# A change to a kernel

A Trainium2 kernel in raw Bass. Each change is traced through the code before it is run; then its result is given, and at the end why.

## The inputs

From the reference program:

~~~python
kernel_name = 'mk_adj_ffn_d1_adj_r2_8a59fe'
~~~

The reference program's inputs, by name, type and shape:

~~~text
x: float32 [8, 2048, 128]
adj: float32 [2048, 2048]
L0_gnn_W: float32 [128, 128]
L0_ffn_router_w: float32 [8, 128]
L0_ffn_w1: float32 [8, 128, 128]
L0_ffn_b1: float32 [8, 128]
L0_ffn_w2: float32 [8, 128, 128]
L0_ffn_b2: float32 [8, 128]
~~~

## The kernel

This version passes the check below. Parts that the changes do not touch are left out, as marked.

~~~python
import concourse.bass as bass
from concourse import mybir
from contextlib import ExitStack
FP32 = mybir.dt.float32
FP32R = mybir.dt.float32r
ALU = mybir.AluOpType
ACT = mybir.ActivationFunctionType
AX = mybir.AxisListType
P = 128
class Plan:
    pass
def wait(eng, semaphore, n):
# ... lines 13 to 16 left out
def gnn_moe_kernel(nc, x, adj, gnn_w, router_w, w1, b1, w2, b2, out):
    B, N, D = x.shape
    E = router_w.shape[0]
    MB = N // P
    CW = 512
    Q = CW // P
    U = 2 * MB
    v = Plan()
    v.x, v.adj, v.gnn_w, v.router_w, v.w1, v.b1, v.w2, v.b2, v.out = x, adj, gnn_w, router_w, w1, b1, w2, b2, out
    v.B, v.N, v.D, v.E, v.MB, v.CW, v.Q, v.U = B, N, D, E, MB, CW, Q, U
# ... lines 27 to 29 left out
    v.z_dram = nc.dram_tensor("z_scratch", (U, P, 2, CW), FP32, kind="Internal").ap()
    v.c_dram = nc.dram_tensor("c_scratch", (U, 3 * E, CW), FP32, kind="Internal").ap()
    v.res_dram = nc.dram_tensor("res_scratch", (U, P, CW), FP32, kind="Internal").ap()
# ... lines 33 to 35 left out
    with ctx:
# ... lines 37 to 47 left out
        def sem(name):
            return ctx.enter_context(nc.semaphore(name))
# ... lines 50 to 58 left out
        v.d_inv = sb("d_inv", [P, MB], FP32)
        v.d_out = sb("d_out", [P, MB], FP32)
# ... lines 61 to 99 left out
        v.x_var = sb("x_var", [P, U, Q], FP32, at)
        v.x_rstd = sb("x_rstd", [P, U, Q], FP32, at)
# ... lines 102 to 115 left out
        T = v.T = 4 * Q
# ... lines 117 to 154 left out
        R = v.R = 4
# ... lines 156 to 188 left out
def project_program(nc, sem, v):
    Q, CW, MB = v.Q, v.CW, v.MB
    ps_x, ps_p = v.banks[4], v.banks[5]
    pr = Plan()
# ... lines 193 to 195 left out
    pr.x_mv_done = x_mv_done = sem("x_mv_done")
# ... lines 197 to 199 left out
    pr.xt_turned = xt_turned = sem("xt_turned")
    pr.xt_copied = xt_copied = sem("xt_copied")
    hw_done = sem("hw_done")
    hw_kept = sem("hw_kept")
    pr.hw_scaled = hw_scaled = sem("hw_scaled")
    y1_made = sem("y1_made")
    y1_hi_done = sem("y1_hi_done")
    pr.y1_lo_done = y1_lo_done = sem("y1_lo_done")
# ... lines 208 to 213 left out
    def load(sp, k):
        h, m = place(k)
        free = k - 3 if k < MB else k - 1
        wait(sp, xt_turned, free)
        wait(sp, x_mv_done, free)
        sp.dma_start(v.x_raw[slot(k)][:, :, :], v.x_units[h, m]).then_inc(x_in[slot(k)], 16)
    def average_w(pe):
        pe.matmul(ps_p[:, 0:P], v.mean_of[:, :], v.gnn_w_sb[:, :], start=True, stop=True).then_inc(w_mean_done, 1)
    def centre_w(dve):
        dve.wait_ge(w_mean_done, 1)
        dve.tensor_tensor(out=v.gnn_w_sb[:, :], in0=v.gnn_w_sb[:, :], in1=ps_p[:, 0:P],
                          op=ALU.subtract).then_inc(w_centred, 1)
    def statistics(dve, k):
        raw = v.x_raw[slot(k)]
        dve.wait_ge(x_in[slot(k)], loads_until(k))
        for q in range(Q):
            dve.bn_stats(out=v.x_stats[:, q, :], in_=raw[:, q, :])
        dve.drain()
        for q in range(Q):
            last = dve.bn_aggr(out=v.x_mv[:, q, :], in_=v.x_stats[:, q, :])
        last.then_inc(x_mv_done, 1)
        dve.wait_ge(x_mv_done, k + 1)
        dve.tensor_scalar(v.x_var[:, k, :], v.x_mv[:, :, 1], v.EPS, None, ALU.add).then_inc(x_var_done, 1)
    def invert(pool, ks):
        a, b = ks[0], ks[-1] + 1
        pool.wait_ge(x_var_done, b)
        pool.tensor_tensor(out=v.x_rstd[:, a:b, :].rearrange("p k q -> p (k q)"),
                           in0=v.x_var[:, a:b, :].rearrange("p k q -> p (k q)"), in1=v.neg_half[:, 0:Q * (b - a)],
                           op=ALU.pow).then_inc(x_rstd_done, b - a)
    def scale_kept(pool, k):
        _, m = place(k)
        pool.wait_ge(x_rstd_done, k + 1)
        pool.wait_ge(hw_kept, k + 1)
        hw = v.hw0[:, m, :].rearrange("p (q f) -> p q f", f=P)
        pool.tensor_tensor(out=hw, in0=hw, in1=v.x_rstd[:, k, :, None].to_broadcast([P, Q, P]),
                           op=ALU.mult).then_inc(hw_scaled, 1)
    def scale_by_d(pool, k):
        _, m = place(k)
        pool.wait_ge(x_rstd_done, k + 1)
        pool.tensor_scalar(v.y_scale[:, m, :], v.x_rstd[:, k, :], v.d_inv[:, m:m + 1], None,
                           ALU.mult).then_inc(y_scale_done, 1)
# ... lines 255 to 280 left out
    def scale(dve, k):
# ... lines 282 to 288 left out
        dve.tensor_tensor(out=v.y1_whole[m][:, :].rearrange("p (q f) -> p q f", f=P),
                          in0=ps_p[:, :].rearrange("p (q f) -> p q f", f=P),
                          in1=v.y_scale[:, m, :, None].to_broadcast([P, Q, P]), op=ALU.mult).then_inc(y1_made, 1)
# ... lines 292 to 300 left out
    pr.load, pr.average_w, pr.centre_w, pr.statistics, pr.invert = load, average_w, centre_w, statistics, invert
    pr.scale_kept, pr.scale_by_d, pr.turn_x, pr.copy_x, pr.project = scale_kept, scale_by_d, turn_x, copy_x, project
    pr.keep, pr.scale, pr.high, pr.low = keep, scale, high, low
    return pr
def stage_program(nc, sem, v):
    MB, Q = v.MB, v.Q
    ps_t = [v.banks[2], v.banks[3]]
    st = Plan()
    diag_done = sem("diag_done")
    st.s_turned = s_turned = sem("s_turned")
    st.hi_made = hi_made = sem("hi_made")
    st.lo_made = lo_made = sem("lo_made")
    st.acc_done = sem("acc_done")
    st.stage_out = [sem(f"stage_out{i}") for i in range(2)]
    def column(u):
        return MB - 1 - u
    def n_groups(u):
        return (column(u) + Q - 1) // Q
    st.groups_before = [sum(n_groups(i) for i in range(u)) for u in range(MB + 1)]
    st.ops_before = [u + st.groups_before[u] for u in range(MB + 1)]
    ops_with = [st.ops_before[u] + 2 + g for u in range(MB) for g in range(n_groups(u))]
# ... lines 322 to 326 left out
    def diagonal(dve, u):
        n = column(u)
        dve.wait_ge(v.deg_step, v.deg_steps_until(n))
        b = block(n, n)
        dve.scalar_tensor_tensor(out=v.s_tri[:, b, :], in0=v.ident[:, :], scalar=v.deg_neg[:, n:n + 1],
                                 in1=v.s_tri[:, b, :], op0=ALU.mult, op1=ALU.add).then_inc(diag_done, 1)
# ... lines 333 to 346 left out
        n, G = column(u), st.groups_before[u] + g
        if G >= 2:
            pe.wait_ge(lo_made, ops_with[G - 2])
        for m in range(Q * g, min(Q * g + Q, n)):
            i = m - Q * g
            last = pe.transpose(ps_t[G % 2][:, i * P:(i + 1) * P], v.s_tri[:, block(n, m), :], v.ident[:, :])
        last.then_inc(s_turned, 1)
    def high_group(act, u, g):
        n, G = column(u), st.groups_before[u] + g
        a, b = Q * g, min(Q * g + Q, n)
        act.wait_ge(s_turned, G + 1)
        act.activation(v.stage[u % 2][:, 0, a:b, :].rearrange("p m f -> p (m f)"), ps_t[G % 2][:, 0:(b - a) * P],
                       ACT.Copy).then_inc(hi_made, 1)
    def low_group(dve, u, g):
        n, G = column(u), st.groups_before[u] + g
        a, b = Q * g, min(Q * g + Q, n)
        dve.wait_ge(hi_made, ops_with[G])
        dve.tensor_tensor(out=v.stage[u % 2][:, 1, a:b, :].rearrange("p m f -> p (m f)"),
                          in0=ps_t[G % 2][:, 0:(b - a) * P],
                          in1=v.stage[u % 2][:, 0, a:b, :].rearrange("p m f -> p (m f)").bitcast(FP32),
                          op=ALU.subtract).then_inc(lo_made, 1)
    st.n_groups, st.diagonal, st.high_direct, st.low_direct = n_groups, diagonal, high_direct, low_direct
    st.turn_group, st.high_group, st.low_group = turn_group, high_group, low_group
    return st
def setup_stage(nc, sem, v):
    E, MB, CW, Q = v.E, v.MB, v.CW, v.Q
    low, up, s_tri, ident = v.low, v.up, v.s_tri, v.ident
    low_in = [sem(f"low_in{i}") for i in range(3)]
    up_in = [sem(f"up_in{i}") for i in range(3)]
    consts_made = sem("consts_made")
    turned = sem("turned")
    summed = v.summed = sem("summed")
    relued = v.relued = sem("relued")
    col_added = sem("col_added")
    col_done = sem("col_done")
# ... lines 382 to 387 stand in the diff
    v.small_loads = 3
# ... lines 389 to 395 stand in the diff
    ps_d = v.banks[7]
    def n_groups(j):
        return j // Q + 1
    first_group = [sum(n_groups(j) for j in ROWS[:r]) for r in range(MB + 1)]
    v.all_groups = first_group[MB]
    def until_row(j):
        return first_group[MB - j]
    def part_of(n):
        return [a <= n < b for a, b in PARTS].index(True)
    v.deg_steps_until = lambda n: STEPS * part_of(n) + 5
    v.deg_steps = STEPS * len(PARTS)
    pr = v.pr = project_program(nc, sem, v)
    st = v.st = stage_program(nc, sem, v)
    def jobs(r):
        return range(job_first[r], job_first[r + 1]) if 0 <= r < MB else range(0)
    def row_part(j, a, b):
        if a < 8:
            return s_tri[:, 16 * a + j:16 * (b - 1) + j + 1:16, :]
        return s_tri[:, 16 * j + a - 120:16 * j + b - 120, :]
    def sync(sp):
# ... lines 416 to 429 stand in the diff
        pool.memset(v.mean_of[:, :], 1.0 / P).then_inc(consts_made, 1)
        pool.memset(v.neg_half[:, :], -0.5).then_inc(consts_made, 1)
        pool.memset(v.col_sum[:, MB - 1, :], 0.0).then_inc(consts_made, 1)
        for e in range(E):
            pool.memset(v.rev_iota[:, :, e:e + 1], float(E - e)).then_inc(consts_made, 1)
        pool.wait_ge(consts_made, 5 + E)
        pool.affine_select(out=ident[:, :], in_=ident[:, :], compare_op=ALU.not_equal, fill=1.0,
                           base=0, pattern=[[-1, P]], channel_multiplier=1).then_inc(consts_made, 1)
        def add_columns(j):
            pool.wait_ge(relued, until_row(j))
            wait(pool, col_added, 14 - j)
            for a, b in ((0, min(j, 8)), (8, j)):
                if b > a:
                    into, row = v.col_sum[:, a:b, :], row_part(j, a, b)
                    if j == MB - 2:
                        last = pool.tensor_copy(into, row)
                    else:
                        last = pool.tensor_tensor(out=into, in0=into, in1=row, op=ALU.add)
            last.then_inc(col_added, 1)
        def root(p):
            a, b = PARTS[p]
            pool.wait_ge(deg_step, STEPS * p + 4)
# ... lines 452 to 468 stand in the diff
            act.dma_start(v.rwt_sb[:, :], v.router_w.rearrange("e d -> d e")).then_inc(small_in, 16)
            act.dma_start(v.b1_sb[:, :], v.b1.rearrange("e h -> h e")).then_inc(small_in, 16)
        def relu(r, j, g):
            n = first_group[r] + g
            act.wait_ge(summed, n + 1)
            row = row_part(j, Q * g, min(Q * g + Q, j + 1))
            act.activation(row, row, ACT.Relu, accum_out=v.deg_low[:, j, g:g + 1]).then_inc(relued, 1)
        def y_high(m):
            act.wait_ge(d_ready, part_of(m) + 1)
            act.wait_ge(pr.hw_scaled, MB - m)
            if m < 8:
                act.wait_ge(summed, first_group[10])
            act.activation(v.y0_hi[:, m, :], v.hw0[:, m, :], ACT.Identity,
# ... lines 482 to 496 stand in the diff
                act.wait_ge(pr.x_mv_done, MB)
                st.high_direct(act, 0)
                for g in range(2):
                    st.high_group(act, 0, g)
# ... lines 501 to 507 stand in the diff
        def turn(r, j, g):
            n = first_group[r] + g
            s = SET[r]
            if g == 0:
                same = [i for i in range(r + 1) if SET[i] == s]
                pe.wait_ge(low_in[s], 16 * len(same))
                if j:
                    pe.wait_ge(up_in[s], 16 * len([i for i in same if ROWS[i]]))
            if n >= 3:
                pe.wait_ge(summed, n - 2)
            for k in range(Q * g, min(Q * g + Q, j + 1)):
                src = up[s][:, k, :] if k < j else low[s][:, j * P:(j + 1) * P]
                i = k - Q * g
                last = pe.transpose(ps_a[n % 3][:, i * P:(i + 1) * P], src, ident[:, :])
            last.then_inc(turned, 1)
        def column_sum(k):
            pe.wait_ge(relued, until_row(MB - 1))
            if part_of(k):
                pe.wait_ge(deg_step, STEPS * (part_of(k) - 1) + 2)
            out = ps_d[:, k:k + 1]
            if k < MB - 1:
                last = pe.matmul(out, s_tri[:, block(MB - 1, k), :], v.one_col[:, :], start=True, stop=(k == MB - 2))
            if k <= MB - 3:
                pe.wait_ge(col_added, 14 - k)
# ... lines 532 to 547 stand in the diff
                pr.project(pe, MB - 1)
                for g in range(2):
                    st.turn_group(pe, 0, g)
            if r == 13:
                for g in range(2, 4):
                    st.turn_group(pe, 0, g)
        column_sum(0)
    def vector(dve):
        dve.memset(v.deg_low[:, :, :], 0.0).then_inc(zeroed, 1)
        def add(r, j, g):
            n = first_group[r] + g
            s = SET[r]
            dve.wait_ge(turned, n + 1)
            a, b = Q * g, min(Q * g + Q, j + 1)
            dve.tensor_tensor(out=row_part(j, a, b),
                              in0=ps_a[n % 3][:, 0:(b - a) * P].rearrange("p (a f) -> p a f", f=P),
                              in1=low[s][:, a * P:b * P].rearrange("p (a f) -> p a f", f=P),
                              op=ALU.add).then_inc(summed, 1)
        def degrees(p):
            a, b = PARTS[p]
            first = STEPS * p
            dve.wait_ge(relued, until_row(a))
            dve.tensor_reduce(out=v.deg_row[:, a:b], in_=v.deg_low[:, a:b, :], axis=AX.X, op=ALU.add).then_inc(deg_step, 1)
            dve.wait_ge(deg_step, first + 1)
            dve.wait_ge(col_done, MB - a)
            dve.tensor_tensor(out=v.deg_raw[:, a:b], in0=ps_d[:, a:b], in1=v.deg_row[:, a:b], op=ALU.add).then_inc(deg_step, 1)
            dve.wait_ge(deg_step, first + 2)
            dve.tensor_scalar(v.deg_none[:, a:b], v.deg_raw[:, a:b], 0.0, None, ALU.is_le).then_inc(deg_step, 1)
            dve.wait_ge(deg_step, first + 3)
            dve.scalar_tensor_tensor(out=v.deg_safe[:, a:b], in0=v.deg_raw[:, a:b], scalar=0.5, in1=v.deg_none[:, a:b],
# ... lines 578 to 603 stand in the diff
                    st.low_group(dve, 0, g)
            if r == 13:
                for g in range(2, 4):
# ... lines 607 to 615 stand in the diff
    stage.sync, stage.gpsimd, stage.tensor, stage.scalar, stage.vector = sync, gpsimd, tensor, scalar, vector
    return stage
def graph_stage(nc, sem, v):
    B, E, MB, CW, Q, U, T = v.B, v.E, v.MB, v.CW, v.Q, v.U, v.T
    ident, pr, st = v.ident, v.pr, v.st
    acc = [v.banks[0], v.banks[1]]
    ps_c, ps_z, ps_r = v.banks[4], v.banks[6], v.banks[7]
    acc_done = st.acc_done
    stage_in = [sem(f"stage_in{i}") for i in range(2)]
    evicted = sem("evicted")
    x_res_in = sem("x_res_in")
    x1_done = sem("x1_done")
    mv_done = sem("mv_done")
    var_done = sem("var_done")
    rstd_done = sem("rstd_done")
    z_done = sem("z_done")
    res_done = sem("res_done")
    zt_done = sem("zt_done")
    z_t_done = sem("z_t_done")
    z_hi_done = sem("z_hi_done")
    z_lo_done = sem("z_lo_done")
    logits_done = sem("logits_done")
    logits_copied = sem("logits_copied")
    route_step = sem("route_step")
    shift_done = sem("shift_done")
    exp_done = sem("exp_done")
    gate_done = sem("gate_done")
    gate_turned = sem("gate_turned")
    gate_copied = sem("gate_copied")
    res_out = [sem(f"res_out{h}") for h in range(2)]
    z_out = [sem(f"z_out{h}") for h in range(2)]
    gate_out = [[sem(f"gate_out{h}{i}") for i in range(2)] for h in range(2)]
    v.acc_done = acc_done
    v.half_stores = [[(res_out[h], 16 * MB), (z_out[h], 16 * MB), (gate_out[h][0], 8 * MB), (gate_out[h][1], 8 * MB)]
                     for h in range(2)]
    STEPS_A, STEPS_B = 11, 6
    STEPS = STEPS_A + STEPS_B
    def half(u):
        return u // MB
    def node_block(u):
        return MB - 1 - u if u < MB else u - MB
    def unit(u):
        return MB * half(u) + node_block(u)
# ... lines 659 to 667 stand in the diff
        if u > MB:
            eng.wait_ge(sems[1], 16 * (u - MB))
        elif u > 0:
            eng.wait_ge(sems[0], 16 * u)
    def sync(sp):
        def store_stage(u):
            sp.wait_ge(st.lo_made, st.ops_before[u + 1])
            sp.dma_start(v.s_dram[node_block(u)], v.stage[u % 2][:, :, :, :].bitcast(FP32)).then_inc(st.stage_out[u % 2], 16)
        def load_stage(n):
            s = (n + 1) % 2
            sp.wait_ge(acc_done, MB + n - 1)
            if n == 2:
                for i in range(2):
                    sp.wait_ge(st.stage_out[i], 16 * 7)
            sp.dma_start(v.stage[s][:, :, :, :].bitcast(FP32), v.s_dram[n]).then_inc(stage_in[s], 16)
        def load_x(u):
            wait(sp, x1_done, u)
            sp.dma_start(v.x_res[:, :, :], v.x_units[half(u), node_block(u)]).then_inc(x_res_in, 16)
        def store_unit(u):
            sp.wait_ge(res_done, u + 1)
            sp.dma_start(v.res_dram[unit(u)], v.res[:, :, :].rearrange("p q f -> p (q f)")).then_inc(res_out[half(u)], 16)
            sp.wait_ge(z_hi_done, u + 1)
            sp.wait_ge(z_lo_done, u + 1)
            sp.dma_start(v.z_dram[unit(u)], v.z_hl[:, :, :].bitcast(FP32)).then_inc(z_out[half(u)], 16)
        v.store_unit = store_unit
        sp.wait_ge(v.summed, v.all_groups)
        for u in range(U):
            if MB < u + 1 < U and node_block(u + 1) >= 2:
                load_stage(node_block(u + 1))
            if u < MB - 2:
                store_stage(u)
            load_x(u)
            for k in jobs(u + 1):
                pr.load(sp, k)
            if u == MB + 4:
                sp.wait_ge(acc_done, MB)
# ... lines 704 to 708 left out
    def tensor(pe):
        S_AT = (2, 4, 10, 13)
        def turn_z(u):
# ... lines 712 to 716 left out
        def route(u):
# ... lines 718 to 723 left out
        def turn_gate(u):
# ... lines 725 to 729 left out
        def between(u, i):
            ahead = u + 1 < MB
            ks = jobs(u)
            if ks and i in (1, 5):
                wait(pe, gate_copied, gates_before[u])
                pr.turn_x(pe, ks[i // 4])
            if ks and i in (6, 9):
                pr.project(pe, ks[i // 9])
            if ahead and i in S_AT and S_AT.index(i) < st.n_groups(u + 1):
                st.turn_group(pe, u + 1, S_AT.index(i))
            if i in (8, 11) and gates_in(u):
                if ks:
                    pe.wait_ge(pr.xt_copied, ks[1] + 1)
                turn_gate(gates_in(u)[i // 11])
            if u and i == 12:
                turn_z(u - 1)
            if u and i == 15:
                route(u - 1)
        pe.wait_ge(v.relued, v.all_groups)
        for u in range(U):
            h = half(u)
            if h == 0:
                s = u % 2
                pe.wait_ge(st.lo_made, st.ops_before[u + 1])
                order = range(MB - 1, -1, -1)
            else:
                s = (u + 1) % 2
                if node_block(u) >= 2:
                    pe.wait_ge(stage_in[s], 16 * (node_block(u) // 2))
                order = range(MB)
            wait(pe, evicted, u - 1)
            out = acc[u % 2]
            for i, m in enumerate(order):
                if u == 0:
                    pe.wait_ge(v.y_lo_done, MB - m)
                if u == MB:
                    pe.wait_ge(pr.y1_lo_done, m + 1)
                y_hi, y_lo = (v.y0_hi[:, m, :], v.y0_lo[:, m, :]) if h == 0 else (v.y1[m][:, 0, :], v.y1[m][:, 1, :])
                s_hi, s_lo = v.stage[s][:, 0, m, :], v.stage[s][:, 1, m, :]
                pe.matmul(out[:, :], s_hi, y_hi, start=(i == 0), stop=False)
                pe.matmul(out[:, :], s_hi, y_lo, start=False, stop=False)
                last = pe.matmul(out[:, :], s_lo, y_hi, start=False, stop=(i == MB - 1))
# ... lines 772 to 778 stand in the diff
            act.wait_ge(acc_done, u + 1)
            wait(act, res_done, u)
            n = node_block(u)
            act.activation(v.x1[:, :, :].rearrange("p q f -> p (q f)"), acc[u % 2][:, :], ACT.Relu,
                           scale=v.d_out[:, n:n + 1]).then_inc(evicted, 1)
        def copy_z(u):
            act.wait_ge(zt_done, u + 1)
            wait(act, logits_done, u)
            wait(act, z_lo_done, u)
            act.activation(v.z_t[:, :], ps_z[:, :], ACT.Copy).then_inc(z_t_done, 1)
            landed(act, z_out, u)
            act.wait_ge(z_t_done, u + 1)
            act.activation(v.z_hl[:, 0, :], v.z_t[:, :], ACT.Copy).then_inc(z_hi_done, 1)
        def exps(batch):
            act.wait_ge(shift_done, batch + 1)
            act.activation(v.expo[:, :, :], v.shifted[:, :, :], ACT.Exp).then_inc(exp_done, 1)
        def copy_gate(u):
            i = u % 2
            act.wait_ge(gate_turned, u + 1)
            if u >= MB + 2:
                act.wait_ge(gate_out[1][i], 16 * ((u - MB) // 2))
            elif u >= 2:
                act.wait_ge(gate_out[0][i], 16 * (u // 2))
            act.activation(v.gate_t[i][:, :], ps_c[0:3 * E, :], ACT.Copy).then_inc(gate_copied, 1)
            act.wait_ge(gate_copied, u + 1)
            act.dma_start(v.c_dram[unit(u)], v.gate_t[i][:, :]).then_inc(gate_out[half(u)][i], 16)
        def store_last(u):
            act.wait_ge(res_done, u + 1)
            act.dma_start(v.res_dram[unit(u)], v.res[:, :, :].rearrange("p q f -> p (q f)")).then_inc(res_out[1], 16)
# ... lines 808 to 821 stand in the diff
                if ks and g < 2:
                    pr.copy_x(act, ks[g])
                if ks and g >= 2:
                    pr.high(act, ks[g - 2])
                if g == 2:
                    for w in gates_in(u)[0:1]:
                        copy_gate(w)
                if ahead and g < st.n_groups(u + 1):
                    st.high_group(act, u + 1, g)
            for w in gates_in(u)[1:2]:
# ... lines 832 to 841 stand in the diff
            pool.wait_ge(var_done, u + 1)
            pool.tensor_tensor(out=v.rstd[:, :], in0=v.var_eps[:, :], in1=v.neg_half[:, 0:Q],
                               op=ALU.pow).then_inc(rstd_done, 1)
            pool.wait_ge(rstd_done, u + 1)
            wait(pool, zt_done, u)
            for q in range(Q):
                last = pool.tensor_scalar(v.z[:, q, :], v.x1[:, q, :], v.mv[:, q, 0:1], v.rstd[:, q:q + 1],
                                          ALU.subtract, ALU.mult)
            last.then_inc(z_done, 1)
            pool.wait_ge(z_done, u + 1)
            landed(pool, res_out, u)
            pool.tensor_tensor(out=v.res[:, :, :], in0=v.x1[:, :, :], in1=v.z[:, :, :], op=ALU.add).then_inc(res_done, 1)
        for u in range(U):
            if u:
                finish_unit(u - 1)
            if jobs(u + 1):
                pr.invert(pool, jobs(u + 1))
                for k in jobs(u + 1):
                    pr.scale_by_d(pool, k)
            if u == MB + 5:
                v.weights_low(pool)
        finish_unit(U - 1)
    def vector(dve):
        def mid(u):
            dve.wait_ge(evicted, u + 1)
            dve.wait_ge(x_res_in, 16 * (u + 1))
            dve.tensor_tensor(out=v.x1[:, :, :], in0=v.x1[:, :, :], in1=v.x_res[:, :, :], op=ALU.add).then_inc(x1_done, 1)
            dve.wait_ge(x1_done, u + 1)
            for q in range(Q):
                dve.bn_stats(out=v.stats[:, q, :], in_=v.x1[:, q, :])
            dve.drain()
            wait(dve, z_done, u)
            for q in range(Q):
                last = dve.bn_aggr(out=v.mv[:, q, :], in_=v.stats[:, q, :])
            last.then_inc(mv_done, 1)
# ... lines 877 to 888 left out
        def pick(batch):
            first = STEPS * batch
            dve.wait_ge(logits_copied, 4 * batch + 4)
            for n, (values, chosen) in enumerate(((v.logits, v.is_1st), (v.others, v.is_2nd))):
                k = first + 6 * n
                dve.tensor_reduce(out=v.top[:, :], in_=values[:, :, :], axis=AX.X, op=ALU.max).then_inc(route_step, 1)
                dve.wait_ge(route_step, k + 1)
                if n == 0:
                    wait(dve, exp_done, batch)
                    dve.tensor_tensor(out=v.shifted[:, :, :], in0=values[:, :, :], in1=spread(v.top),
                                      op=ALU.subtract).then_inc(shift_done, 1)
                dve.tensor_tensor(out=v.same[:, :, :], in0=values[:, :, :], in1=spread(v.top),
                                  op=ALU.is_equal).then_inc(route_step, 1)
                dve.wait_ge(route_step, k + 2)
                dve.tensor_tensor(out=v.key[:, :, :], in0=v.same[:, :, :], in1=v.rev_iota[:, :, :],
                                  op=ALU.mult).then_inc(route_step, 1)
                dve.wait_ge(route_step, k + 3)
                dve.tensor_reduce(out=v.top_key[:, :], in_=v.key[:, :, :], axis=AX.X, op=ALU.max).then_inc(route_step, 1)
                dve.wait_ge(route_step, k + 4)
                dve.tensor_tensor(out=chosen[:, :, :], in0=v.key[:, :, :], in1=spread(v.top_key),
                                  op=ALU.is_equal).then_inc(route_step, 1)
                dve.wait_ge(route_step, k + 5)
                if n == 0:
                    dve.scalar_tensor_tensor(out=v.others[:, :, :], in0=chosen[:, :, :], scalar=-3.0e38, in1=values[:, :, :],
                                             op0=ALU.mult, op1=ALU.add).then_inc(route_step, 1)
                    dve.wait_ge(route_step, k + 6)
        def weigh(batch):
            first = STEPS * batch + STEPS_A
            dve.tensor_tensor(out=v.same[:, :, :], in0=v.is_1st[:, :, :], in1=v.is_2nd[:, :, :],
                              op=ALU.add).then_inc(route_step, 1)
            dve.wait_ge(exp_done, batch + 1)
            dve.tensor_reduce(out=v.sum_all[:, :], in_=v.expo[:, :, :], axis=AX.X, op=ALU.add)
            dve.wait_ge(route_step, first + 1)
            dve.tensor_tensor(out=v.picked[:, :, :], in0=v.expo[:, :, :], in1=v.same[:, :, :],
                              op=ALU.mult).then_inc(route_step, 1)
            dve.wait_ge(route_step, first + 2)
            dve.tensor_reduce(out=v.sum_top[:, :], in_=v.picked[:, :, :], axis=AX.X, op=ALU.add).then_inc(route_step, 1)
            dve.wait_ge(route_step, first + 3)
            dve.scalar_tensor_tensor(out=v.guarded[:, :], in0=v.sum_all[:, :], scalar=1e-12, in1=v.sum_top[:, :],
                                     op0=ALU.mult, op1=ALU.max).then_inc(route_step, 1)
            dve.wait_ge(route_step, first + 4)
            dve.reciprocal(v.inv_top[:, :], v.guarded[:, :]).then_inc(route_step, 1)
            dve.wait_ge(route_step, first + 5)
            gate, high, low = (v.gate_parts[:, :, i * E:(i + 1) * E] for i in range(3))
            wait(dve, gate_turned, 4 * batch)
            dve.tensor_tensor(out=gate, in0=v.picked[:, :, :], in1=spread(v.inv_top), op=ALU.mult).then_inc(route_step, 1)
            dve.wait_ge(route_step, first + 6)
            dve.tensor_copy(high.bitcast(FP32R), gate)
            dve.drain()
            dve.tensor_tensor(out=low.bitcast(FP32R), in0=gate, in1=high, op=ALU.subtract).then_inc(gate_done, 1)
        for u in range(U):
            ahead = u + 1 < MB
            ks = jobs(u)
# ... lines 942 to 948 stand in the diff
                    st.low_group(dve, u + 1, g)
                if ks and g < 2:
# ... lines 951 to 965 stand in the diff
    stage.sync, stage.gpsimd, stage.tensor, stage.scalar, stage.vector = sync, gpsimd, tensor, scalar, vector
    return stage
def graph_tail(parts, t):
    for part, u in parts.get(t, []):
        part(u)
def expert_stage(nc, sem, v):
    E, MB, CW, Q, U, R = v.E, v.MB, v.CW, v.Q, v.U, v.R
    ps_h = [v.banks[2], v.banks[3]]
    ps_o = [v.banks[0], v.banks[1]]
    ps_t = v.banks[5]
    LAG = 3
    weights_in = [sem(f"weights_in{i}") for i in range(2)]
    b2_in = sem("b2_in")
    b2_placed = sem("b2_placed")
    w_hi_made = sem("w_hi_made")
    w_lo_made = sem("w_lo_made")
    z_in = [sem(f"z_in{i}") for i in range(2)]
    c_in = [sem(f"c_in{i}") for i in range(2)]
    c_all_in = [sem(f"c_all_in{i}") for i in range(4)]
    r_in = [sem(f"r_in{i}") for i in range(2)]
    h_done = sem("h_done")
    gelu_done = sem("gelu_done")
    gated_done = sem("gated_done")
    hi_done = sem("hi_done")
    lo_done = sem("lo_done")
    o_done = sem("o_done")
    ot_copied = sem("ot_copied")
    o_turned = sem("o_turned")
    fin_done = sem("fin_done")
    stored = [sem(f"stored{i}") for i in range(2)]
    def load_weights(sp):
        sp.dma_start(v.w_raw[:, 0, :, :], v.w1.rearrange("e d h -> d e h")).then_inc(weights_in[0], 16)
        sp.dma_start(v.w_raw[:, 1, :, :], v.w2.rearrange("e h d -> h e d")).then_inc(weights_in[1], 16)
        for i in range(2):
            sp.dma_start(v.b2_raw[i * E:(i + 1) * E, :], v.b2).then_inc(b2_in, 16)
    def weights_high(act):
# ... lines 1002 to 1018 left out
    def over_units(eng, body):
        for s in range(2):
            body(0, s, s)
        with eng.Fori(1, U // 2) as h:
            for s in range(2):
                body(h, s, 2 * h + s)
    def sync(sp):
        def body(h, s, u):
# ... lines 1027 to 1029 left out
            if known and u == 1:
                sp.wait_ge(v.acc_done, U - 1)
            unit_gates = v.c_dram[bass.ds(u, 1)]
            for half in range(2):
                first = half * E // 2
                wait(sp, gated_done, E * (u - 2) + first + E // 2 if not known else 0)
                sp.dma_start(v.c_all[s][:, first:first + E // 2, :],
                             unit_gates[:, first:first + E // 2, :].rearrange(
# ... lines 1038 to 1061 left out
    def gpsimd(pool):
# ... lines 1063 to 1069 left out
        for s in range(2):
            pool.wait_ge(stored[s], 16 * (U // 2))
    def tensor(pe):
# ... lines 1073 to 1101 left out
        def body(h, s, u):
            known = isinstance(u, int)
            for e in range(E):
# ... lines 1105 to 1111 left out
                if known:
                    graph_tail(v.tail_tensor, E * u + e)
        over_units(pe, body)
        for e in range(E - LAG, E):
            down_product(1, U - 1, e)
        turn_out(U - 1)
    def scalar(act):
# ... lines 1119 to 1133 left out
        def body(h, s, u):
            known = isinstance(u, int)
            for e in range(E):
# ... lines 1137 to 1143 left out
                if known:
                    graph_tail(v.tail_scalar, E * u + e)
        over_units(act, body)
        high(U - 1, E - 1)
        copy_out(U - 1, 1)
    def vector(dve):
        def scale(u, s, e):
# ... lines 1151 to 1155 left out
            dve.tensor_tensor(out=v.gated[e % R][:, :], in0=v.c_all[s][:, e, :], in1=v.act_h[e % R][:, :],
                              op=ALU.mult).then_inc(gated_done, 1)
# ... lines 1158 to 1179 left out
        low(U - 1, E - 1)
        finish(U - 1, 1)
# ... lines 1182 to 1199 left out
~~~

## The check

Each version is built for the chip and then run in the instruction-level simulator with its race detector on. The run must end, and the outputs must be finite and agree with the reference within bounds. A version can fail by a data race, a semaphore race, a deadlock, NaN or inf, wrong values, a read of memory that it has not written, or a refusal by the build. The simulator fills memory that was never written with NaN and refuses most reads of bytes that still belong to an earlier tile. The race detector takes semaphore waits and drains, with what follows from them, as order. Queue order serves between TensorE's matmuls and transposes, except in the row-tile case below; on another engine it does not order a compute instruction's write after an earlier compute instruction's read, whatever the distance. It also counts as data races, when nothing orders them, two engines on one PSUM bank and 32-partition quadrant, reads included; two matmuls from different row tiles of one tiling mode into one bank and quadrant; and two Pool instructions in which different Q7 cores both read or both write the same 16 partitions, the cores being counted from each operand's start partition. A wait on an engine's compute instruction covers its earlier compute instructions. Most reads of SBUF or PSUM bytes last written under another tensor's name are refused, padding included.

## Change 1, to the kernel above

~~~diff
--- before.py
+++ after.py
@@ -382,6 +382,7 @@
     zeroed = sem("zeroed")
     deg_step = v.deg_step = sem("deg_step")
     d_ready = v.d_ready = sem("d_ready")
+    d_out_made = v.d_out_made = sem("d_out_made")
     y_hi_done = sem("y_hi_done")
     y_lo_done = v.y_lo_done = sem("y_lo_done")
     small_in = v.small_in = sem("small_in")
@@ -389,7 +390,7 @@
     ROWS = list(range(MB - 1, -1, -1))
     SET = [r % 3 if r < 12 else 1 + r % 2 for r in range(MB)]
     PARTS = [(8, 16), (3, 8), (0, 3)]
-    STEPS = 6
+    STEPS = 5
     JOBS = [2, 2, 2, 2, 1, 1, 1, 1, 1, 1, 1, 1, 0, 0, 0, 0]
     job_first = [sum(JOBS[:r]) for r in range(MB + 1)]
     ps_a = [v.banks[0], v.banks[1], v.banks[6]]
@@ -416,14 +417,14 @@
         for r, j in enumerate(ROWS):
             s = SET[r]
             before = [i for i in range(r) if SET[i] == s]
+            for k in jobs(r):
+                pr.load(sp, k)
             if before:
                 sp.wait_ge(summed, first_group[before[-1] + 1])
             sp.dma_start(low[s][:, 0:(j + 1) * P], v.adj[j * P:(j + 1) * P, 0:(j + 1) * P]).then_inc(low_in[s], 16)
             if j:
                 sp.dma_start(up[s][:, 0:j, :],
                              v.adj[0:j * P, j * P:(j + 1) * P].rearrange("(i p) n -> p i n", p=P)).then_inc(up_in[s], 16)
-            for k in jobs(r):
-                pr.load(sp, k)
     def gpsimd(pool):
         pool.memset(ident[:, :], 0.0).then_inc(consts_made, 1)
         pool.memset(v.one_col[:, :], 1.0).then_inc(consts_made, 1)
@@ -452,17 +453,21 @@
             pool.tensor_tensor(out=v.d_inv[:, a:b], in0=v.deg_safe[:, a:b], in1=v.neg_half[:, a:b],
                                op=ALU.pow).then_inc(d_ready, 1)
         for r, j in enumerate(ROWS):
-            if jobs(r):
-                pr.invert(pool, jobs(r))
             if 1 <= j <= MB - 2:
                 add_columns(j)
-            for k in jobs(r - 3):
-                pr.scale_kept(pool, k)
+            if r in (2, 4, 8, 12):
+                first = 4 * (2, 4, 8, 12).index(r)
+                pr.invert(pool, range(first, first + 4))
             if r == 9:
                 root(0)
+            if r in (10, 11, 12, 13):
+                for k in range(2 * (r - 10), 2 * (r - 10) + 2):
+                    pr.scale_kept(pool, k)
             if r == 14:
                 root(1)
         root(2)
+        for k in range(8, MB):
+            pr.scale_kept(pool, k)
     def scalar(act):
         act.dma_start(v.gnn_w_sb[:, :], v.gnn_w).then_inc(small_in, 16)
         with nc.allow_non_contiguous_dma(reason="small transposed constants"):
@@ -482,15 +487,12 @@
                            scale=v.d_inv[:, m:m + 1]).then_inc(y_hi_done, 1)
         act.wait_ge(zeroed, 1)
         for r, j in enumerate(ROWS):
-            for g in range(n_groups(j)):
-                relu(r, j, g)
-            for k in jobs(r - 1):
+            for k in jobs(r):
                 pr.copy_x(act, k)
                 if k:
                     pr.keep(act, k - 1)
-            if r in (10, 11):
-                for m in range(15 - 4 * (r - 10), 11 - 4 * (r - 10), -1):
-                    y_high(m)
+            for g in range(n_groups(j)):
+                relu(r, j, g)
             if r == 12:
                 pr.keep(act, MB - 1)
                 act.wait_ge(pr.xt_turned, MB)
@@ -501,7 +503,7 @@
             if r == 13:
                 for g in range(2, 4):
                     st.high_group(act, 0, g)
-        for m in range(7, -1, -1):
+        for m in range(MB - 1, -1, -1):
             y_high(m)
     def tensor(pe):
         pe.wait_ge(consts_made, 6 + E)
@@ -532,16 +534,15 @@
             if k != MB - 2:
                 last = pe.matmul(out, v.col_sum[:, k, :], v.one_col[:, :], start=(k == MB - 1), stop=True)
             last.then_inc(col_done, 1)
+        pe.wait_ge(small_in, 16 * v.small_loads)
+        pr.average_w(pe)
         for r, j in enumerate(ROWS):
-            for g in range(n_groups(j)):
-                turn(r, j, g)
-            if r == 1:
-                pe.wait_ge(small_in, 16 * v.small_loads)
-                pr.average_w(pe)
-            for k in jobs(r - 1):
+            for k in jobs(r):
                 pr.turn_x(pe, k)
                 if k:
                     pr.project(pe, k - 1)
+            for g in range(n_groups(j)):
+                turn(r, j, g)
             if j + 1 < MB:
                 column_sum(j + 1)
             if r == 12:
@@ -578,26 +579,23 @@
                                      op0=ALU.mult, op1=ALU.add).then_inc(deg_step, 1)
             dve.wait_ge(deg_step, first + 4)
             dve.tensor_scalar(v.deg_neg[:, a:b], v.deg_safe[:, a:b], -2.0, None, ALU.mult).then_inc(deg_step, 1)
-            dve.wait_ge(d_ready, p + 1)
-            dve.tensor_scalar(v.d_out[:, a:b], v.d_inv[:, a:b], -0.5, None, ALU.mult).then_inc(deg_step, 1)
+        def outward():
+            dve.wait_ge(d_ready, len(PARTS))
+            dve.tensor_scalar(v.d_out[:, :], v.d_inv[:, :], -0.5, None, ALU.mult).then_inc(d_out_made, 1)
         def y_low(m):
             dve.wait_ge(y_hi_done, MB - m)
             dve.scalar_tensor_tensor(out=v.y0_lo[:, m, :], in0=v.hw0[:, m, :], scalar=v.d_inv[:, m:m + 1],
                                      in1=v.y0_hi[:, m, :].bitcast(FP32), op0=ALU.mult,
                                      op1=ALU.subtract).then_inc(y_lo_done, 1)
+        pr.centre_w(dve)
         for r, j in enumerate(ROWS):
+            for k in jobs(r):
+                pr.statistics(dve, k)
             for g in range(n_groups(j)):
                 add(r, j, g)
-            if r == 1:
-                pr.centre_w(dve)
-            for k in jobs(r):
-                pr.statistics(dve, k)
-            if r == 9:
+            if r == 10:
                 degrees(0)
                 st.diagonal(dve, 0)
-            if r in (10, 11):
-                for m in range(15 - 4 * (r - 10), 11 - 4 * (r - 10), -1):
-                    y_low(m)
             if r == 12:
                 st.low_direct(dve, 0)
                 for g in range(2):
@@ -607,9 +605,10 @@
                     st.low_group(dve, 0, g)
             if r == 14:
                 degrees(1)
-        for m in range(7, 2, -1):
+        degrees(2)
+        for m in range(MB - 1, 2, -1):
             y_low(m)
-        degrees(2)
+        outward()
         for m in range(2, -1, -1):
             y_low(m)
     stage = Plan()
@@ -659,9 +658,9 @@
     def jobs(u):
         return [MB + 2 * (u - 8), MB + 2 * (u - 8) + 1] if 8 <= u < MB else []
     def gates_in(u):
-        if u < 6 or (u - 6) % 4 > 1:
+        if u < 7 or (u - 7) % 4 > 1:
             return []
-        first = 4 * ((u - 6) // 4) + 2 * ((u - 6) % 4)
+        first = 4 * ((u - 7) // 4) + 2 * ((u - 7) % 4)
         return [first, first + 1]
     gates_before = [sum(len(gates_in(i)) for i in range(u)) for u in range(U + 1)]
     def landed(eng, sems, u):
@@ -772,7 +771,7 @@
                 if i == MB - 1:
                     last.then_inc(acc_done, 1)
                 between(u, i + 1)
-        v.tail_tensor = {5: [(turn_z, U - 1)], 7: [(route, U - 1)], 12: [(turn_gate, U - 4)], 13: [(turn_gate, U - 3)],
+        v.tail_tensor = {1: [(turn_gate, U - 6)], 2: [(turn_gate, U - 5)], 5: [(turn_z, U - 1)], 7: [(route, U - 1)], 12: [(turn_gate, U - 4)], 13: [(turn_gate, U - 3)],
                          14: [(turn_gate, U - 2)], 15: [(turn_gate, U - 1)]}
     def scalar(act):
         def evict(u):
@@ -808,14 +807,12 @@
             act.wait_ge(z_hi_done, u + 1)
             act.wait_ge(z_lo_done, u + 1)
             act.dma_start(v.z_dram[unit(u)], v.z_hl[:, :, :].bitcast(FP32)).then_inc(z_out[1], 16)
-        act.wait_ge(v.deg_step, v.deg_steps)
+        act.wait_ge(v.d_out_made, 1)
         for u in range(U):
             ahead = u + 1 < MB
             ks = jobs(u)
             if u:
                 evict(u - 1)
-            if u >= 5 and (u - 5) % 4 == 0:
-                exps((u - 5) // 4)
             if ahead:
                 st.high_direct(act, u + 1)
             for g in range(4):
@@ -832,10 +829,12 @@
                 copy_gate(w)
             if u:
                 copy_z(u - 1)
+            if u >= 5 and u % 4 == 1:
+                exps((u - 5) // 4)
             if u == MB + 5:
                 v.weights_high(act)
         evict(U - 1)
-        v.tail_scalar = {6: [(copy_z, U - 1)], 8: [(store_last, U - 1)], 9: [(exps, 7)], 13: [(copy_gate, U - 4)],
+        v.tail_scalar = {2: [(copy_gate, U - 6)], 3: [(copy_gate, U - 5)], 6: [(copy_z, U - 1)], 8: [(store_last, U - 1)], 9: [(exps, 7)], 13: [(copy_gate, U - 4)],
                          14: [(copy_gate, U - 3)], 15: [(copy_gate, U - 2), (copy_gate, U - 1)]}
     def gpsimd(pool):
         def finish_unit(u):
@@ -942,7 +941,8 @@
             if u:
                 mid(u - 1)
             if ahead:
-                st.diagonal(dve, u + 1)
+                if u == 0:
+                    st.diagonal(dve, 1)
                 st.low_direct(dve, u + 1)
             for g in range(4):
                 if ahead and g < st.n_groups(u + 1):
@@ -951,15 +951,17 @@
                     pr.scale(dve, ks[g])
                 if ks and g >= 2:
                     pr.low(dve, ks[g - 2])
+                if g == 1 and u >= 5 and u % 4 == 1:
+                    pick((u - 5) // 4)
+                if g == 1 and u >= 6 and u % 4 == 2:
+                    weigh((u - 6) // 4)
             for k in jobs(u + 1):
                 pr.statistics(dve, k)
+            if u + 2 < MB:
+                st.diagonal(dve, u + 2)
             if u:
                 z_low(u - 1)
                 copy_logits(u - 1)
-            if u >= 4 and u % 4 == 0:
-                pick(u // 4 - 1)
-            if u >= 5 and u % 4 == 1:
-                weigh((u - 5) // 4)
         mid(U - 1)
         v.tail_vector = {6: [(z_low, U - 1)], 8: [(copy_logits, U - 1), (pick, 7)], 10: [(weigh, 7)]}
     stage = Plan()
~~~

### Trace

1. Hunks in diff order.
 - New semaphore `d_out_made`.
 - `STEPS` in `setup_stage` goes from 6 to 5, which moves the `deg_step` thresholds that count past part 0's steps.
 - Sync: `pr.load` for `jobs(r)` now precedes row r's adjacency loads (`x_raw`, `low`, `up`).
 - Pool: `invert` runs in groups of four at r = 2, 4, 8, 12. `scale_kept` runs at r = 10..13 and after `root(2)` (`x_rstd`, `hw0`).
 - Scalar: `copy_x`/`keep` use `jobs(r)` ahead of `relu`, and all `y_high` calls move to the end.
 - Tensor: `average_w` comes first, and `turn_x`/`project` for `jobs(r)` precede `turn` (banks 4, 5, and 0, 1, 6).
 - Vector: the `d_out` step leaves `degrees` and becomes `outward`. `centre_w` is first, `statistics` precedes `add`, and `degrees(0)` with `diagonal(0)` moves from r = 9 to r = 10. All `y_low` calls move to the end.
 - Graph: `gates_in` is shifted by one unit, with extra tail entries for `turn_gate` and `copy_gate`. Scalar waits for `d_out_made`. `exps`, `pick`, `weigh` and `diagonal` move.

2. `STEPS = 5`. The increments left in `degrees(p)` are the reduce (first+1), `deg_raw` (first+2), `deg_none` (first+3), `deg_safe` (first+4) and `deg_neg` (first+5). That is five per part. `deg_steps_until` gives 5, 10 and 15, each being the `deg_neg` of that part. `root(p)` waits for `STEPS * p + 4`, which is `deg_safe`: 4, 9, 14. The counts agree.

3. Loads and x units. `load(5)`, at r = 2, waits for `xt_turned` 2 and `x_mv_done` 2. Units 0 and 1 are both turned and given statistics at r = 0. `load(7)`, at r = 3, needs 4, met by r = 1. Sync's row loads wait for `summed` of an earlier row in the same set. For r = 3, set 0, that is `first_group[1]` = 4, before any r = 3 work. No cycle is visible here. The waits inside `turn_x`, `copy_x`, `keep` and `project` are left out, so nothing more is claimed of them.

4. Pool inverts. Does `invert` at r = 2 ask for something too late? It covers units 0..3 and waits for `x_var_done` 4, from statistics at r = 0 and 1. At r = 4 units 4..7 come from r = 2 and 3. At r = 8 units 8..11 come from r = 4..7, and at r = 12 units 12..15 come from r = 8..11. `scale_kept(0)` at r = 10 waits for `hw_kept` 1 and `x_rstd_done` 1, both produced much earlier. These close.

5. Column sums against `degrees(0)`. Tensor calls `column_sum(j + 1)` at the end of row r, with j = 15 - r, so column 16 - r:
 - r = 1 gives column 15.
 - r = 8 gives column 8.
 - r = 9 gives column 7.
 - r = 14 gives column 2.

 `degrees(0)` needs `dve.wait_ge(col_done, MB - a)` = 8, met by columns 15..8 at r = 8. It also needs `relued` up to row 8, which is r = 7. Neither explains a need to wait for row 10, but neither is unmet.

6. The opposite direction is `if part_of(k): pe.wait_ge(deg_step, STEPS * (part_of(k) - 1) + 2)`. For k = 7, `PARTS` gives (3, 8), so `part_of` is 1 and the threshold is 5 * 0 + 2 = 2. This keeps the tensor engine out of bank 7 until vector has read `ps_d[:, 8:16]`. Who raises `deg_step` to 2? Only `degrees(0)`, through its `deg_raw` instruction. The other printed increments on `deg_step` are all inside `degrees` too.

7. Position of that increment on the vector queue. The loop body for r = 10 is now `statistics` of `jobs(10)` (unit 14), then `add(10, j=5, g)` for g = 0 and 1, then `if r == 10: degrees(0)`. `add(10, 5, 0)` begins with `dve.wait_ge(turned, n + 1)`, n = `first_group[10]`. Group counts for rows 15..6 are 4, 4, 4, 4, 3, 3, 3, 3, 2, 2 = 32, so n = 32 and the wait is for `turned` 33.

8. Position of `turned` 33 on the tensor queue. Rows 0..9 give 32 increments. The 33rd is `turn(10, 5, 0)`. The body of r = 9 ends with `column_sum(7)`, and `turn(10, ...)` comes only in the next iteration. So the tensor engine waits at r = 9 for `deg_step` 2. Could the queue pass over that wait? The wait is explicit and stands ahead of the r = 10 instructions on the same stream. The Trainium skill's PSUM page says matmuls start and complete in program order; the only pull-ahead it allows is LDWEIGHTS, which raises nothing here.

9. The loop closes. Tensor at r = 9 waits for `deg_step` ≥ 2. Vector reaches that increment only after `turned` ≥ 33. `turned` stands at 32, and the 33rd increment is behind tensor's own wait. Vector can finish the r = 9 adds, but statistics of unit 14 or the `turned` wait then stops it. In either case `degrees(0)` is not reached. In the old placement `degrees(0)` followed row 9's adds, which need `turned` 32 only, so the cycle did not exist.

10. Does the same happen for part 1? `column_sum(2)` at r = 14 waits for 5 * 1 + 2 = 7, from `degrees(1)`, placed after the r = 14 adds. Row 14's `turn` is issued before `column_sum(2)`, so that pair would be sound. Pool's `root(0)` at r = 9 waits for `deg_step` 4 and so also stalls, but as a consequence. `column_sum(7)` needs `col_added` 7, which rows 14..8 supply by r = 7, so Pool is not the cause.

11. Remaining places, briefly.
 - `outward` waits for `d_ready` 3 and follows `degrees(2)`. Scalar's `d_out_made` wait covers the `v.d_out` read in `evict`.
 - `gates_in`: u = 7 gives gates 0, 1, u = 8 gives 2, 3, u = 31 gives 24, 25, and the tail supplies 26..31. All 32 gates appear once.
 - `pick(0)` at u = 5 needs `logits_copied` 4, and `copy_logits(3)` ran at u = 4. `weigh(0)` at u = 6 needs `exp_done` 1, issued by scalar at the end of u = 5.
 - `diagonal(u + 2)` with the special case for 1 covers 1..15 once each.

 None of these introduces an earlier fault among the printed lines.

12. Weighing. The stalled pair in steps 6 to 9 depends on no timing: every schedule puts tensor at `column_sum(7)` and leaves vector before `degrees(0)`. The swapped x work at early rows is the only ground for an earlier fault, and its printed waits hold. The forecast is a deadlock in the setup stage, at row 9 on tensor and row 10 on vector.

Verdict before the run: it deadlocks (chance of passing: 2 in 100).

### Result

The version deadlocked.

~~~text
DeadlockException: Deadlock detected!
simulate(): machine quiescent with 17 timeline(s) still parked — deadlock:
  Core 0: PE waits for DVE, DVE waits for PE.
  The program has branches, so an instruction said to be still to come may never run.
  Core 0: PE is stuck at I-1765 (Matmult, kernel.py:531): deg_step (Sem113) is 0 and must be >= 2. DVE I-6261 (TensorReduce, kernel.py:571) would add 1, but comes 2 instructions after I-6257, where DVE is stuck; 14 more instructions would add to it.
  Core 0: DVE is stuck at I-6257 (TensorTensor, kernel.py:563): turned (Sem107) is 32 and must be >= 33. PE I-1786 (Matmult, kernel.py:523) would add 1, but comes 16 instructions after I-1765, where PE is stuck; 7 more instructions would add to it.
  Core 0: SP is stuck at I-261 (DMACopy, kernel.py:424): summed (Sem108) is 32 and must be >= 34. DVE I-6257 (TensorTensor, kernel.py:563) would add 1, but DVE 
~~~

## Trying a fix

Steps 6 to 9 found it: PE is stuck in `column_sum(7)` with `deg_step` 0 of 2, DVE in `add(10, 5, 0)` with `turned` 32 of 33. `degrees(0)` must return to row 9, ahead of that add; dropping PE's wait would expose bank 7.

~~~diff
--- before.py
+++ after.py
@@ -594,5 +594,5 @@
             for g in range(n_groups(j)):
                 add(r, j, g)
-            if r == 10:
+            if r == 9:
                 degrees(0)
                 st.diagonal(dve, 0)
~~~

After row 9's adds, `degrees(0)` needs `relued` up to row 8 and `col_done` 8, both supplied by r = 8, so `deg_step` reaches 2 and `column_sum(7)` runs; `root(0)` gets its 4 as well. `degrees(1)` already follows row 14's adds. The rest of the change stays. The remaining risk is a race or wait hidden so far in the left-out helpers or the rearranged routing; the printed counts show none, so a pass is likely. Chance of passing: 86 in 100.

The patched version passed the check.

The pass confirms that `degrees(0)` and `diagonal(0)` after row 9's adds break the cycle, and that nothing it hid fails the check; the version was not run on a chip. It cures the fault without a new wait. Only the delay to row 10 is given up. "`degrees(0)` must return to row 9" is too strong: moving `column_sum(7)` behind both of row 10's `turn` calls would also break this cycle; behind `turn(10, 5, 0)` alone, vector would still wait in `add(10, 5, 1)` for `turned` 34. `degrees(1)` needs no such mending.

## Why change 1 failed

The deciding rule is that each engine passes its explicit waits in program order, so two engines deadlock when the increment that each owes stands behind the wait at which it is stuck. It follows from the order of the two streams. Before the change, `degrees(0)` stood behind row 9's adds, and tensor issued that row's `turn` calls ahead of `column_sum(7)`. A chip would likely hang too (not run): the Trainium skill's page on debugging hangs lists unsatisfiable semaphore waits as a cause.

The trace in hindsight. Steps 6 to 9 decided it, and their counts match the message. Step 9 left open whether statistics of unit 14 or the `turned` wait stops vector; the message settles it as the `turned` wait. Step 10's claim that part 1 would be sound is borne out: the patched version passed with `degrees(1)` still at r = 14. Steps 3 and 11 could not rule out trouble in left-out lines; the patched version passed with the x work and the routing as the change had placed them.

To carry over. When a block that raises a semaphore moves to a later loop trip on one engine, find the trip in which another engine waits for it. Then check that no wait which the moved block now stands behind needs, directly or through a third engine, an increment that stands behind that other engine's wait.
